# A change to a kernel

A Trainium2 kernel in raw Bass. Each change is traced through the code before it is run; then its result is given, and at the end why.

## The inputs

From the reference program:

~~~python
kernel_name = 'mk_decoder_preln_d2_seqx_r4_7da46f'
~~~

The reference program's inputs, by name, type and shape:

~~~text
x: float32 [2, 1024, 256]
ctx_1024: float32 [2, 154, 256]
mask_BxSxS2_bk1: bool [2, 1024, 154]
L0_attn_Wq: float32 [256, 512]
L0_attn_Wk: float32 [256, 1024]
L0_attn_Wv: float32 [256, 512]
L0_attn_Wb: float32 [256, 8]
L0_attn_Wa: float32 [256, 4]
L0_attn_Wg: float32 [256, 256]
L0_attn_Wo: float32 [256, 256]
L0_attn_A_log: float32 [4]
L0_attn_dt_bias: float32 [4]
L0_attn_wq_conv: float32 [512, 4]
L0_attn_wk_conv: float32 [1024, 4]
L0_attn_wv_conv: float32 [512, 4]
L0_attn_o_norm_weight: float32 [64]
L0_xattn_Wq: float32 [1024, 256]
L0_xattn_bq: float32 [1024]
L0_xattn_Wkv: float32 [2048, 256]
L0_xattn_bkv: float32 [2048]
L0_xattn_Wo: float32 [256, 1024]
L0_xattn_bo: float32 [256]
L0_ffn_Wg: float32 [256, 8]
L0_ffn_W1: float32 [8, 256, 1024]
L0_ffn_b1: float32 [8, 1024]
L0_ffn_W2: float32 [8, 1024, 256]
L0_ffn_b2: float32 [8, 256]
L1_attn_Wqkv: float32 [768, 256]
L1_attn_Wproj: float32 [256, 256]
L1_attn_bproj: float32 [256]
L1_xattn_Wq: float32 [256, 256]
L1_xattn_bq: float32 [256]
L1_xattn_Wk: float32 [256, 256]
L1_xattn_bk: float32 [256]
L1_xattn_Wv: float32 [256, 256]
L1_xattn_bv: float32 [256]
L1_xattn_Wo: float32 [256, 256]
L1_xattn_bo: float32 [256]
L1_ffn_gate_w: float32 [32, 256]
L1_ffn_gate_bias: float32 [32]
L1_ffn_expert_gate: float32 [32, 128, 256]
L1_ffn_expert_up: float32 [32, 128, 256]
L1_ffn_expert_down: float32 [32, 256, 128]
L1_ffn_shared_gate: float32 [256, 256]
L1_ffn_shared_up: float32 [256, 256]
L1_ffn_shared_down: float32 [256, 256]
~~~

## The kernel

This version passes the check below. Parts that the changes do not touch are left out, as marked.

~~~python
from contextlib import ExitStack
import numpy as np
import concourse.bass as bass
from concourse import mybir
F32 = mybir.dt.float32
F32R = mybir.dt.float32r
BF16 = mybir.dt.bfloat16
I32 = mybir.dt.int32
U8 = mybir.dt.uint8
ALU = mybir.AluOpType
ACT = mybir.ActivationFunctionType
AX = mybir.AxisListType.X
P = 128
B, T, D = 2, 1024, 256
NT = B * T // P
TB = T // P
KD = D // P
S2 = 154
HALF = S2 // 2
# ... lines 20 to 22 left out
R = P // B
CT = R // NH
NC = T // CT
NB = 8
BT_ = T // NB
CB = BT_ // CT
NCH = (H * DK + NH * H * DK + NH * H * DV) // P
LEVELS = [1, 2, 4, 8, 16, 32]
XH, XD = 16, 64
NE0, FF, CAP = 8, 1024, 512
DIGIT = 3
AH, AD, WIN = 16, 16, 128
NE1, TOPK, NG, TOPG, FI, RSCALE = 32, 8, 4, 2, 128, 2.5
NSH = 2
# ... lines 37 to 64 left out
    at, n = {}, 0
    for k, a in c.items():
        at[k] = (n, a.shape[1])
# ... lines 68 to 79 left out
class Count:
    def __init__(self, sem):
        self.sem, self.n, self.at = sem, 0, {}
    def mark(self, *step):
        self.n += 1
        self.at[step] = self.n
class Bank:
    def __init__(self, ap, filled, emptied):
        self.ap, self.filled, self.emptied, self.n, self.at = ap, filled, emptied, 0, {}
    def turn(self, *step):
        self.n += 1
        self.at[step] = self.n
class Engine:
    def __init__(self, e, own):
        self.e, self.own, self.n, self.known = e, own, 0, {}
    def wait_ge(self, sem, value):
        if value > self.known.get(id(sem), 0):
            self.e.wait_ge(sem, value)
            self.known[id(sem)] = value
# ... lines 99 to 105 left out
def program(nc, a, out, stages="ABCDEF"):
    _, at, _, _ = constant_arrays()
    with ExitStack() as ctx:
        def sem(name):
            return ctx.enter_context(nc.semaphore(name))
        def sb(name, shape, dt=F32, ctx=ctx):
            return ctx.enter_context(nc.sbuf_tensor(name, shape, dt))
# ... lines 113 to 115 left out
        X = sb("X", [P, NT, D])
# ... lines 117 to 124 left out
        wa = sb("wa", [P, 8192])
        XT = sb("XT", [P, KD, B * T])
        ctxT, b_bk, c_wg = sb("ctxT", [P, KD, B * S2]), sb("b_bk", [P, XH * XD // P]), sb("c_wg", [P, KD, 32])
        around_c = ctx.enter_context(ExitStack())
        wb = sb("wb", [P, 8192], ctx=around_c)
# ... lines 130 to 135 left out
        x_back = [sem(f"x_back{i}") for i in range(NT // 2)]
        x_in = [sem(f"x_in{i}") for i in range(4)]
        x_done = {}
# ... lines 139 to 145 stand in the diff
                tiles = slice(i * NT // 4, (i + 1) * NT // 4)
                y.e.dma_start(X[:, tiles, :], a["x"].rearrange("b (t p) d -> p (b t) d", p=P)[:, tiles, :]).then_inc(x_in[i], 16)
            load_x(0)
# ... lines 149 to 154 left out
        def weight_view(name, w, lo, part=P):
            k, n = a[name].shape[0] // part, a[name].shape[1]
            return w[0:part, lo:lo + k * n].rearrange("p (k n) -> p k n", k=k), lo + k * n
        def by_rows(name, part=P):
            return a[name].rearrange("(k p) n -> p k n", p=part)
# ... lines 160 to 162 left out
        def fence(e, k):
# ... lines 164 to 167 left out
            else:
                for done, value in x_done[stages[stages.index(k) - 1]]:
                    e.wait_ge(done, value)
# ... lines 171 to 192 left out
        def ln_filled(e, k, n2):
            e.wait_ge(ln_home[k, n2].filled, ln_home[k, n2].at["ln", k, n2])
        def ln_emptied(e, k, n2):
            e.wait_ge(ln_home[k, n2].emptied, ln_home[k, n2].at["ln", k, n2])
        def out_emptied(e, k, n):
            e.wait_ge(out_home[k, n].emptied, out_home[k, n].at[k, "out", n])
        def place_of(k, n2):
            return ln_places.index((k, n2)) % 2
        def ln_dve(v, s):
            what, k, n2 = s
            tiles = (2 * n2, 2 * n2 + 1)
            if what == "stat":
                for n in tiles:
                    v.step(v.e.bn_stats(stats[:, n, :], X[:, n, :]))
# ... lines 207 to 209 left out
                i.then_inc(ln_var.sem, 1)
            elif what == "norm":
                i = ln_places.index((k, n2))
# ... lines 213 to 219 stand in the diff
                                          ALU.subtract, ALU.mult)
                i.then_inc(xn_ready.sem, 1)
        def ln_pool(g, s):
# ... lines 223 to 229 left out
        def ln_pe(t, s):
            _, k, n2 = s
            b = ln_home[k, n2]
            t.wait_ge(ident_in, 16)
            t.wait_ge(xn_ready.sem, xn_ready.at[k, n2])
            t.wait_ge(b.emptied, b.at["ln", k, n2] - 1)
# ... lines 236 to 240 left out
        def ln_act(c, s):
# ... lines 242 to 244 left out
            c.e.activation(XT[:, :, n2 * 2 * P:(n2 + 1) * 2 * P], b.ap.rearrange("p (k c) -> p k c", k=KD),
                           ACT.Copy).then_inc(b.emptied, 1)
        def stage_a(sx):
            t_ = lambda name, shape, dt=F32: sb("a_" + name, shape, dt, ctx=sx)
            wqkv, lo = weight_view("a_wqkv", wa, 0)
            wba, lo = weight_view("a_wba", wa, lo)
            wg, lo = weight_view("a_wg", wa, lo)
            wo, lo = weight_view("a_wo", wa, lo)
            spare = {"wa": [wa, lo], "wb": [wb, 0]}
            def place(home, *shape):
                w, first = spare[home]
# ... lines 256 to 345 left out
            for t in range(-2, NC + 4):
                C, A_, B_ = t, t + 1, t + 2
# ... lines 348 to 457 left out
            last = ("conv", NB - 1, tiles[-1])
# ... lines 459 to 468 left out
            def sync(y):
# ... lines 470 to 478 left out
                for n in range(NB):
                    part = slice(n * CB * H, (n + 1) * CB * H)
# ... lines 481 to 492 left out
            def tensor(t):
                for s in order:
# ... lines 495 to 509 left out
                    elif what == "z":
# ... lines 511 to 514 left out
                        for c in range(CP):
                            for j in range(KD):
                                for bb in range(B):
                                    first = bb * T + c * R
# ... lines 519 to 690 left out
            def vector(v):
                par = const("par")
                for s in order:
# ... lines 694 to 699 left out
                    if what == "conv":
                        _, n, c = s
                        A_ = acc_of(n, c)
# ... lines 703 to 711 left out
                    elif what == "gates":
# ... lines 713 to 728 left out
                        else:
# ... lines 730 to 739 left out
                            first, second = (by_parity(eKd)[both(q)] for q in range(B))
# ... lines 741 to 746 left out
                    elif what == "small":
                        n = s[1]
                        cs = slice(n * CB, (n + 1) * CB)
                        C = cn[:, n % 2]
# ... lines 751 to 983 left out
                        g_.e.tensor_tensor(e_, e_, const("after").unsqueeze(1).broadcast_to([P, CB * H, R]),
                                           ALU.add).then_inc(shifted.sem, 1)
# ... lines 986 to 1029 left out
        def stage_b(sx):
            t_ = lambda name, shape, dt=F32: sb("b_" + name, shape, dt, ctx=sx)
            MT, QB, NPB = XH * XD // P, 2 * P, 4
            U = NT * XH // 4
            bq, bk = t_("bq", [P, MT]), b_bk
# ... lines 1035 to 1064 stand in the diff
                    order += [("out", n)] + [("stat", "C", n // 2)] * (n % 2)
                for what, first in (("norm", 12), ("ln", 13)):
                    n2 = (u - first) // 8
                    order += [(what, "C", n2)] * ((u - first) % 8 == 0 and 0 <= n2 < NT // 2 - 1)
            at, turns = {}, 0
            for s in order:
                k = ("B",) + s
                what = s[0]
# ... lines 1073 to 1080 stand in the diff
                        biased.mark(s[1])
                    continue
                if what == "score":
                    max_ready.mark(s[1])
# ... lines 1085 to 1088 left out
                if what == "key":
                    i = s[1] % 4
                else:
                    i = 4 + turns % 4
# ... lines 1093 to 1105 stand in the diff
            emptied = lambda e, *s: e.wait_ge(at[s].emptied, at[s].at[("B",) + s])
            free = lambda e, *s: e.wait_ge(at[s].emptied, at[s].at[("B",) + s] - 1)
            rows = lambda par: slice(par * XD, (par + 1) * XD)
            pair = lambda ap: ap[:, 0:2 * S2].rearrange("p (h n) -> p h n", h=2)
# ... lines 1110 to 1116 left out
            def sync(y):
                y.e.dma_start(ctxT[:, :, :], a["ctxT"].rearrange("(k p) n -> p k n", p=P)).then_inc(k_in, 16)
                y.e.dma_start(bk[:, :], a["b_bk"]).then_inc(k_in, 16)
                for used, value in wqkv_used:
                    y.wait_ge(used, value)
                y.e.dma_start(wk, by_rows("b_wk")).then_inc(k_in, 16)
                y.e.dma_start(wv, by_rows("b_wv")).then_inc(v_in, 16)
                fence(y, "B")
                y.e.dma_start(bv[:, :], on_all("b_bv")).then_inc(v_in, 16)
                y.e.dma_start(wq, by_rows("b_wq")).then_inc(q_in, 16)
# ... lines 1127 to 1132 stand in the diff
                    if what == "key":
                        m = s[1]
                        t.wait_ge(k_in, 48)
                        free(t, *s)
# ... lines 1137 to 1140 left out
                    elif what == "ln":
                        ln_pe(t, s)
                    elif what == "value":
                        _, bb, hf, n = s
                        first = bb * S2 + hf * HALF
                        t.wait_ge(v_in, 32)
                        free(t, *s)
                        for j in range(KD):
                            i = t.e.matmul(b.ap[0:HALF, :], ctxT[:, j, first:first + HALF], wv[:, j, n * 512:(n + 1) * 512],
                                           start=j == 0, stop=j == KD - 1, skip_group_check=True)
# ... lines 1151 to 1162 stand in the diff
                        n, q = unit(u)
                        bb = n // TB
                        emptied(t, "query", n // 2, 2 * q)
                        emptied(t, "query", n // 2, 2 * q + 1)
                        for m in range(MT - 4, MT):
# ... lines 1168 to 1170 left out
                        for j in range(2):
                            for par in range(2):
                                m, r = 2 * q + j, rows(par)
                                i = t.e.matmul(pair(b[par].ap)[:, j, :], Q[n // 2 % 2][r, m, n % 2 * P:(n % 2 + 1) * P],
                                               KT[r, m, bb * S2:(bb + 1) * S2], start=True, stop=True,
                                               tile_position=(par * XD, 0), skip_group_check=True)
                                if j:
                                    i.then_inc(b[par].filled, 1)
                    elif what == "turn":
                        _, u, par = s
                        t.wait_ge(scaled.sem, scaled.at[u,])
# ... lines 1182 to 1186 left out
                    elif what == "mix":
                        u = s[1]
                        n, q = unit(u)
                        emptied(t, "turn", u, 0)
                        emptied(t, "turn", u, 1)
                        for w in (2, 3):
                            emptied(t, "value", 1, w // 2, w % 2)
                        free(t, *s)
                        for j in range(2):
                            for hf in range(2):
                                for par in range(2):
                                    i = t.e.matmul(b.ap[rows(par), j * P:(j + 1) * P], V[:, n // TB, hf, 4 * q + 2 * j + par, :],
                                                   PT[2 * (u % 2) + par][:, j, hf, :], start=hf == 0, stop=hf == 1,
                                                   tile_position=(0, par * XD), skip_group_check=True)
                        i.then_inc(b.filled, 1)
                    elif what == "out":
# ... lines 1203 to 1212 stand in the diff
                for s in order:
                    what, b = s[0], at.get(s)
                    if what in ("stat", "norm"):
                        if s[1] == "C" and what == "stat":
# ... lines 1217 to 1222 stand in the diff
                    elif what == "value":
                        _, bb, hf, n = s
                        v.wait_ge(v_in, 32)
                        filled(v, *s)
                        v.e.tensor_tensor(V[:, bb, hf, n * 8:(n + 1) * 8, 0:XD],
                                          b.ap[0:HALF, :].rearrange("p (h d) -> p h d", d=XD),
                                          bv[0:HALF, n * 512:(n + 1) * 512].rearrange("p (h d) -> p h d", d=XD),
                                          ALU.add).then_inc(b.emptied, 1)
                    elif what == "score":
# ... lines 1232 to 1237 left out
                        i.then_inc(max_ready.sem, 1)
                    elif what == "scale":
                        u = s[1]
                        if u >= NPB:
                            v.wait_ge(scaled.sem, scaled.at[u - NPB,])
                        scores_emptied(v, u)
                        v.e.reciprocal(rec[:, u % NPB], total[:, u % NPB]).then_inc(inverted.sem, 1)
                    elif what == "turn":
                        _, u, par = s
                        if u > 1:
# ... lines 1248 to 1253 stand in the diff
                        filled(v, *s)
                        v.e.tensor_tensor(X[:, n, :], X[:, n, :], b.ap[:, 0:D], ALU.add).then_inc(b.emptied, 1)
            def scalar(c):
                fence(c, "B")
                c.wait_ge(k_in, 48)
                for s in order:
                    what, b = s[0], at.get(s)
                    if what == "key":
# ... lines 1262 to 1269 stand in the diff
                        filled(c, *s)
                        if n2 > 1:
                            scores_filled(c, 8 * (n2 - 1) - 1)
                        c.e.activation(Q[n2 % 2][:, m, :], b.ap[:, 0:QB], ACT.Identity, bias=bq[:, m:m + 1],
                                       scale=XD ** -0.5).then_inc(b.emptied, 1)
                    elif what == "exp":
                        u = s[1]
                        if u >= NPB:
                            filled(c, "turn", u - NPB, 1)
                            c.wait_ge(inverted.sem, inverted.at[u - NPB,])
                        c.wait_ge(max_ready.sem, max_ready.at[u,])
                        for par in range(2):
                            half = at["score", u][par]
                            for j in range(2):
                                i = c.e.activation(Pm[u % NPB][:, par, j, :], pair(half.ap)[:, j, :], ACT.Exp,
                                                   bias=mx[:, u % NPB, par, j:j + 1], accum_out=total[:, u % NPB, par, j:j + 1])
                            i.then_inc(half.emptied, 1)
                    elif what == "mix":
                        u = s[1]
                        n, q = unit(u)
# ... lines 1290 to 1302 stand in the diff
                        p_ = Pm[u % NPB][:].rearrange("p a b n -> p (a b) n")
                        g.e.tensor_tensor(p_, p_, bc(rec[:, u % NPB].rearrange("p a b -> p (a b)"), S2),
                                          ALU.mult).then_inc(scaled.sem, 1)
                    elif s[0] == "bias":
                        n2 = s[1]
                        g.wait_ge(q_in, 64)
                        g.wait_ge(xn_ready.sem, xn_ready.at["B", n2])
                        both = X[:, 2 * n2:2 * n2 + 2, :]
                        g.e.tensor_tensor(both, both, bo[:, :].unsqueeze(1).broadcast_to([P, 2, D]), ALU.add).then_inc(biased.sem, 1)
            return tensor, vector, scalar, gpsimd, sync
        def stage_c(sx):
# ... lines 1314 to 1320 left out
            NU, NW, NR, FH, HW = 4 * NE0, 4, 8, FT // 4, 1024
            raw = [wa[:, i * HW:(i + 1) * HW] for i in range(NR)]
            wp = [t_(f"wp{i}", [P, 2, HW], F32R) for i in range(NW)]
            whole = lambda part: part.bitcast(F32)
# ... lines 1325 to 1348 left out
            v_in, g_in, x_out, iota_ready = weights_in["C"], sem("c_router_in"), sem("c_x_out"), sem("c_iota_ready")
            wt_in = [sem(f"c_expert_in{i}") for i in range(NR)]
# ... lines 1351 to 1354 left out
            counted, tied, chosen, coded, index_ready, weighed, high_done, split_done, ex_high, used, low_done, hidden, turned, listed = (
                Count(sem("c_" + n)) for n in names)
# ... lines 1357 to 1421 left out
            filled = lambda e, *s: e.wait_ge(at[s].filled, at[s].at[("C",) + s])
            emptied = lambda e, *s: e.wait_ge(at[s].emptied, at[s].at[("C",) + s])
            free = lambda e, *s: e.wait_ge(at[s].emptied, at[s].at[("C",) + s] - 1)
            down_filled = lambda e, e_, half: e.wait_ge(banks[3 + half].filled, banks[3 + half].at["C", "down", e_])
            down_emptied = lambda e, e_, half: e.wait_ge(banks[3 + half].emptied, banks[3 + half].at["C", "down", e_])
            def fetch(y, u):
                e_, cols = u // 4, slice(u % 4 * FF // 4, (u % 4 + 1) * FF // 4)
                y.e.dma_start(w1(raw[u % NR]), a["c_w1"][e_][:, cols].rearrange("(k p) n -> p k n", p=P)).then_inc(wt_in[u % NR], 16)
                y.e.dma_start(w2(raw[u % NR]), a["c_w2"][e_][cols, :].rearrange("(f p) n -> p f n", p=P)).then_inc(wt_in[u % NR], 16)
# ... lines 1431 to 1436 left out
            def split(e, u):
                done = split_done if on_pool(u) else low_done
                e.wait_ge(done.sem, done.at[u,])
# ... lines 1440 to 1450 stand in the diff
                    out_emptied(y, "B", 2 * n2 + 1)
                    y.e.dma_start(dram(summed, n2), X[:, 2 * n2:2 * n2 + 2, :]).then_inc(x_out, 16)
                    y.wait_ge(xn_ready.sem, xn_ready.at["C", n2])
                    y.e.dma_start(dram(normed, n2), xn[:, place_of("C", n2)]).then_inc(stored[place_of("C", n2)], 16)
# ... lines 1455 to 1458 left out
                for u in range(NR, NU):
                    split(y, u - NR)
                    fetch(y, u)
                y.wait_ge(scattered, 16 * SB * NE0)
                for n2 in range(NT // 2):
                    y.e.dma_start(X[:, 2 * n2:2 * n2 + 2, :], dram(summed, n2)).then_inc(x_back[n2], 16)
            def three(t, out_, lhsT, rhs, first, last):
                for n, (x, y) in enumerate(((1, 0), (0, 1), (0, 0))):
                    i = t.e.matmul(out_, lhsT[x], rhs[y], start=first and n == 0, stop=last and n == 2, skip_group_check=True)
                return i
            def tensor(t):
                for s in order:
# ... lines 1471 to 1476 left out
                    if what == "down":
# ... lines 1478 to 1480 left out
                        for m in range(SB):
                            half = banks[3 + m // 2]
                            if f == 0 and m % 2 == 0:
                                t.wait_ge(half.emptied, half.at["C", "down", e_] - 1)
                            cols = slice(m * P, (m + 1) * P)
# ... lines 1486 to 1534 left out
                    elif what == "up":
# ... lines 1536 to 1541 left out
                        cols = slice(f % FH * P, (f % FH + 1) * P)
# ... lines 1543 to 1546 left out
            def rank(v, b):
                part = lambda lo: b.ap[:, lo:lo + P].rearrange("p (e n) -> p e n", e=NE0)
# ... lines 1549 to 1553 left out
            def vector(v):
                fence(v, "C")
                for s in order:
# ... lines 1557 to 1626 left out
                    elif what == "split" and not on_pool(s[1]):
                        u = s[1]
                        v.wait_ge(high_done.sem, high_done.at[u,])
                        v.e.tensor_tensor(wp[u % NW][:, 1], raw[u % NR], whole(wp[u % NW][:, 0]),
                                          ALU.subtract).then_inc(low_done.sem, 1)
                    elif what == "turn":
                        _, e_, m = s
                        v.wait_ge(ex_high.sem, ex_high.at[e_, m])
                        cols = slice(m * P, (m + 2) * P)
                        v.e.tensor_tensor(exT[e_ % 2][:, 1, :, cols], b.ap.rearrange("p (k c) -> p k c", k=KD),
                                          whole(exT[e_ % 2][:, 0, :, cols]), ALU.subtract).then_inc(b.emptied, 1)
                    elif what == "up":
# ... lines 1639 to 1643 left out
                        v.e.tensor_tensor(hp[j % NH_][:, 1], b.ap, whole(hp[j % NH_][:, 0]), ALU.subtract).then_inc(b.emptied, 1)
# ... lines 1645 to 1659 left out
            def scalar(c):
                fence(c, "C")
                for s in order:
# ... lines 1663 to 1665 left out
                    elif what == "logits":
                        filled(c, *s)
                        c.e.activation(ST[:, :], b.ap, ACT.Exp, scale=-1.0).then_inc(b.emptied, 1)
                    elif what == "split":
                        u = s[1]
                        c.wait_ge(wt_in[u % NR], 32 * (u // NR + 1))
                        if u >= NW:
                            down_part(c, last_part(u - NW))
                        c.e.activation(wp[u % NW][:, 0], raw[u % NR], ACT.Copy).then_inc(high_done.sem, 1)
                    elif what == "turn":
# ... lines 1676 to 1680 left out
                        c.e.activation(exT[e_ % 2][:, 0, :, m * P:(m + 2) * P], b.ap.rearrange("p (k c) -> p k c", k=KD),
                                       ACT.Copy).then_inc(ex_high.sem, 1)
                    elif what == "up":
# ... lines 1684 to 1690 left out
                        c.e.activation(b.ap, b.ap, ACT.Gelu, bias=b1[:, j:j + 1]).then_inc(hidden.sem, 1)
            def gpsimd(g):
# ... lines 1693 to 1697 left out
                for s in order:
                    if s[0] == "flip":
# ... lines 1700 to 1703 left out
                        g.step(g.e.tensor_tensor(rest[:], S[:], info[:, :, :, 2], ALU.subtract)); g.settle()
                        g.step(g.e.tensor_copy(info[:, :, :, 3], rest[:])); g.settle()
                        g.step(g.e.tensor_tensor(rest[:], rest[:], info[:, :, :, 3], ALU.subtract)); g.settle()
                        g.e.tensor_copy(info[:, :, :, 4], rest[:]).then_inc(listed.sem, 1)
                    elif s[0] == "split" and on_pool(s[1]):
                        u = s[1]
                        g.wait_ge(high_done.sem, high_done.at[u,])
                        g.e.tensor_tensor(wp[u % NW][:, 1], raw[u % NR], whole(wp[u % NW][:, 0]),
                                          ALU.subtract).then_inc(split_done.sem, 1)
                    elif s[0] == "pick":
# ... lines 1714 to 1720 stand in the diff
                        for m in range(SB):
                            g.e.indirect_dma_start(ex[e_ % 2][:, m, :], None, normed,
                                                   bass.IndirectOffsetOnAxis(idx[:, e_, m:m + 1], 0),
# ... lines 1724 to 1736 left out
        def stage_d(sx):
# ... lines 1738 to 1740 left out
            wqkv, lo = weight_view("d_wqkv", wd, 0)
            wo, lo = weight_view("d_wo", wd, lo)
# ... lines 1743 to 1749 left out
            raw, rot = t_("raw", [P, 2 * D]), t_("rot", [P, 2 * D])
# ... lines 1751 to 1754 left out
            AOT = [t_(f"AOT{i}", [P, KD, P]) for i in range(2)]
            w_in = weights_in["D"]
            cleared, window_ready = sem("d_cleared"), sem("d_window_ready")
            max_ready, rotated, biased = (Count(sem("d_" + n)) for n in ("max_ready", "rotated", "biased"))
# ... lines 1759 to 1816 left out
            of = lambda g, r: (g % 2) * 4 + r
# ... lines 1818 to 1820 left out
            def tensor(t):
                for s in order:
# ... lines 1823 to 1829 left out
                    if what in ("project", "values"):
                        n = s[1]
                        lo, hi = (0, 2 * D) if what == "project" else (2 * D, 3 * D)
# ... lines 1833 to 1903 left out
            def vector(v):
                v.wait_ge(const_in, 48)
                fence(v, "D")
                for s in order:
# ... lines 1908 to 1917 left out
                    elif what == "score":
                        _, g, r = s
                        lo = P if len(tiles(g // 2)) == 1 else 0
# ... lines 1921 to 1924 left out
                    elif what == "turn" and s[2] > 1:
                        _, g, r = s
                        lo = P if len(tiles(g // 2)) == 1 else 0
# ... lines 1928 to 1954 left out
            def scalar(c):
                fence(c, "D")
                for s in order:
# ... lines 1958 to 1976 left out
                    elif what == "keys" and s[2] == 0:
# ... lines 1978 to 1982 left out
                        c.e.activation(QT[:, :, n % 3, :], b.ap.rearrange("p (m c) -> p m c", m=NQ4), ACT.Copy,
                                       scale=AD ** -0.5).then_inc(b.emptied, 1)
                    elif what == "exp":
                        _, g, r = s
                        b = at["score", g, r]
                        lo = P if len(tiles(g // 2)) == 1 else 0
# ... lines 1989 to 1991 left out
                        for j in range(2):
                            i = c.e.activation(Pm[of(g, r)][:, j, lo:], pair(b.ap)[:, j, lo:], ACT.Exp,
                                               bias=mx[:, of(g, r), j:j + 1])
                        i.then_inc(b.emptied, 1)
                    elif what == "turn" and s[2] < 2:
                        _, g, r = s
                        lo = P if len(tiles(g // 2)) == 1 else 0
# ... lines 1999 to 2053 left out
                        g.wait_ge(xn_ready.sem, xn_ready.at["D", n2])
# ... lines 2055 to 2057 left out
        def stage_e(sx):
            t_ = lambda name, shape, dt=F32: sb("e_" + name, shape, dt, ctx=sx)
            MT, NPB = AH * 32 // P, 8
            G = 2 * NT
            wq, lo = weight_view("e_wq", wb, 0)
            wk, lo = weight_view("e_wk", wb, lo)
            wv, lo = weight_view("e_wv", wb, lo)
            wo, lo = weight_view("e_wo", wb, lo)
# ... lines 2066 to 2075 left out
            AOT = [t_(f"AOT{i}", [P, KD, P]) for i in range(2)]
# ... lines 2077 to 2275 left out
            def scalar(c):
                fence(c, "E")
                c.wait_ge(w_in, 144)
                for s in order:
                    what, b = s[0], at.get(s)
                    if what == "key":
                        filled(c, *s)
                        c.e.activation(KT[:, s[1], :], b.ap[:, 0:B * S2], ACT.Identity,
                                       bias=bk[:, s[1]:s[1] + 1]).then_inc(b.emptied, 1)
                    elif what == "ln":
                        ln_act(c, s)
                    elif what == "query":
# ... lines 2288 to 2293 left out
                        c.e.activation(Q[n4 % 2][:, m, :], b.ap, ACT.Identity, bias=bq[:, m:m + 1],
                                       scale=sc).then_inc(b.emptied, 1)
# ... lines 2296 to 2336 left out
        def stage_f(sx):
            t_ = lambda name, shape, dt=F32: sb("f_" + name, shape, dt, ctx=sx)
            NEX, NR, NQ = NE1 + NSH, 5, NT // 4
# ... lines 2340 to 2342 left out
            XH, XL = (t_(name, [P, KD, B * T], F32R) for name in ("XH", "XL"))
            Wp = [t_(f"wp{i}", [P, 2, 3 * D], F32R) for i in range(2)]
            whole = lambda part: part.bitcast(F32)
# ... lines 2346 to 2356 left out
            high_done, split_done, x_high, x_low, high_ready, parts_ready = (
# ... lines 2358 to 2409 left out
            def fetch(y, j):
                e_ = expert[j]
                y.e.dma_start(wr[j % NR][:, 0:2 * D].rearrange("p (k n) -> p k n", k=4),
                              a["f_gu"][e_].rearrange("(k p) n -> p k n", p=P)).then_inc(wr_in[j % NR], 16)
                y.e.dma_start(wr[j % NR][:, 2 * D:3 * D], a["f_d"][e_]).then_inc(wr_in[j % NR], 16)
# ... lines 2415 to 2423 left out
            def three(t, out_, lhsT, rhs, k, nk):
                for n, (x, y) in enumerate(((1, 0), (0, 1), (0, 0))):
                    i = t.e.matmul(out_, lhsT[x], rhs[y], start=n == 0 and k == 0, stop=n == 2 and k == nk - 1,
                                   skip_group_check=True)
                return i
            def tensor(t):
                for s in order:
# ... lines 2431 to 2449 left out
                    elif what == "up":
# ... lines 2451 to 2456 left out
                        for b, lo in zip(pair(p), (0, D)):
                            t.wait_ge(b.emptied, b.at["F", "up", p] - 1)
                            for k in range(KD):
                                cols = slice(lo + k * FI, lo + (k + 1) * FI)
                                i = three(t, b.ap, (wp[:, 0, cols], wp[:, 1, cols]), (XH[:, k, tok], XL[:, k, tok]), k, KD)
                            i.then_inc(b.filled, 1)
                    elif what == "down":
# ... lines 2464 to 2467 left out
                        for m in range(2):
                            cols = slice((2 * half + m) * P, (2 * half + m + 1) * P)
# ... lines 2470 to 2522 left out
            def vector(v):
                fence(v, "F")
                for s in order:
# ... lines 2526 to 2528 left out
                    elif what == "high":
                        tok = slice(s[1] * 4 * P, (s[1] + 1) * 4 * P)
                        v.wait_ge(x_high.sem, x_high.at[s[1],])
                        v.e.tensor_tensor(XL[:, :, tok], XT[:, :, tok], whole(XH[:, :, tok]), ALU.subtract).then_inc(x_low.sem, 1)
                    elif what == "route":
                        route(v, s[1])
                    elif what == "up":
# ... lines 2536 to 2545 left out
                        v.e.tensor_tensor(hp[i][:, 1], hid[i][:, :], whole(hp[i][:, 0]), ALU.subtract).then_inc(parts_ready.sem, 1)
                    elif what == "down":
# ... lines 2548 to 2552 left out
                        for m in range(2):
                            n = p % 4 * 4 + 2 * half + m
                            part = b.ap[:, m * D:(m + 1) * D]
# ... lines 2556 to 2560 left out
            def scalar(c):
                fence(c, "F")
                for s in order:
                    what, b = s[0], at.get(s)
                    if what == "split":
                        j = s[1]
                        c.wait_ge(wr_in[j % NR], 32 * (j // NR + 1))
# ... lines 2568 to 2570 left out
                        c.e.activation(Wp[j % 2][:, 0], wr[j % NR], ACT.Copy).then_inc(high_done.sem, 1)
                    elif what == "ln":
                        ln_act(c, s)
                    elif what == "high":
# ... lines 2575 to 2577 left out
                        c.e.activation(XH[:, :, tok], XT[:, :, tok], ACT.Copy).then_inc(x_high.sem, 1)
                    elif what == "logits":
                        filled(c, *s)
                        c.e.activation(ST[:, :], b.ap, ACT.Exp, scale=-1.0).then_inc(b.emptied, 1)
                    elif what == "up":
# ... lines 2583 to 2593 left out
                        c.e.activation(hp[i][:, 0], hid[i][:, :], ACT.Copy).then_inc(high_ready.sem, 1)
            def gpsimd(g):
                fence(g, "F")
                for s in order:
                    if s[0] == "stat":
                        ln_pool(g, s)
                    if s[0] != "split":
                        continue
                    j = s[1]
                    g.wait_ge(high_done.sem, high_done.at[j,])
                    g.e.tensor_tensor(Wp[j % 2][:, 1], wr[j % NR], whole(Wp[j % 2][:, 0]), ALU.subtract).then_inc(split_done.sem, 1)
            return tensor, vector, scalar, gpsimd, sync
# ... lines 2606 to 2612 stand in the diff
            elif k == "D":
                wb = sb("wb_d", [P, 3072], ctx=around_c)
                ahead = {"mask8": sb("e_mask8", [P, NT, S2], U8, around_c), "keep": sb("e_keep", [P, NT, S2], F32, around_c),
                         "bq": sb("e_bq", [P, AH * 32 // P], F32, around_c), "bk": sb("e_bk", [P, AH * 32 // P], F32, around_c),
                         "bv": sb("e_bv", [P, D], F32, around_c), "bo": sb("e_bo", [P, D], F32, around_c),
                         "in": weights_in["E"], "keep_ready": sem("e_keep_ready")}
            with ExitStack() as sx:
                parts.append(stage[k](sx))
# ... lines 2621 to 2623 left out
        def _(e):
            t = Engine(e, own["pe"])
            for part in parts:
# ... lines 2627 to 2643 left out
        def _(e):
# ... lines 2645 to 2648 left out
            for done, value in x_done[stages[-1]]:
                y.wait_ge(done, value)
            for n in range(NT):
                e.dma_start(out.rearrange("b (t p) d -> p (b t) d", p=P)[:, n, :], X[:, n, :]).then_inc(out_written, 16)
            e.wait_ge(out_written, 16 * NT)
def lay_out(i):
    f = np.ascontiguousarray
    wide, _, masks, small = constant_arrays()
# ... lines 2657 to 2663 left out
    cols = lambda v: v.reshape(-1, P).T
# ... lines 2665 to 2704 left out
~~~

## The check

Each version is built for the chip and then run in the instruction-level simulator with its race detector on. The run must end, and the outputs must be finite and agree with the reference within bounds. A version can fail by a data race, a semaphore race, a deadlock, NaN or inf, wrong values, a read of memory that it has not written, or a refusal by the build. The simulator fills memory that was never written with NaN and refuses most reads of bytes that still belong to an earlier tile. The race detector takes semaphore waits and drains, with what follows from them, as order. Queue order serves between TensorE's matmuls and transposes, except in the row-tile case below; on another engine it does not order a compute instruction's write after an earlier compute instruction's read, whatever the distance. It also counts as data races, when nothing orders them, two engines on one PSUM bank and 32-partition quadrant, reads included; two matmuls from different row tiles of one tiling mode into one bank and quadrant; and two Pool instructions in which different Q7 cores both read or both write the same 16 partitions, the cores being counted from each operand's start partition. A wait on an engine's compute instruction covers its earlier compute instructions. Most reads of SBUF or PSUM bytes last written under another tensor's name are refused, padding included.

## Change 1, to the kernel above

~~~diff
--- before.py
+++ after.py
@@ -139,7 +139,7 @@
         ln_var, ln_rstd, xn_ready = (Count(sem(n)) for n in ("ln_var", "ln_rstd", "xn_ready"))
         ln_home, ln_places, out_home = {}, [], {}
         stored = [sem(f"normed_out{i}") for i in range(2)]
-        wqkv_used, values_used = [], []
+        wqkv_used, values_used, b_split = [], [], []
         weights_in = {k: sem(f"weights_{k}_in") for k in stages if k != "F"}
         def load_constants(y):
             def load_x(i):
@@ -213,7 +213,7 @@
                 if i > 1:
                     ln_filled(v, *ln_places[i - 2])
                     if ln_places[i - 2][0] == "C":
-                        v.wait_ge(stored[i % 2], 16 * (ln_places[i - 2][1] // 2 + 1))
+                        v.wait_ge(stored[i % 2], 16 * sum(stage_ == "C" for stage_, _ in ln_places[i % 2:i - 1:2]))
                 v.wait_ge(ln_rstd.sem, ln_rstd.at[k, n2])
                 for m, n in enumerate(tiles):
                     i = v.e.tensor_scalar(xn[:, place_of(k, n2), m, :], X[:, n, :], mv[:, n, 0:1], rs[:, 1, n:n + 1],
@@ -1035,30 +1035,38 @@
             bv, bo = t_("bv", [P, XH * XD]), t_("bo", [P, D])
             wk, lo = weight_view("b_wk", wa, 0)
             wv, lo = weight_view("b_wv", wa, lo)
-            wq, lo = weight_view("b_wq", wb, 0)
-            wo, lo = weight_view("b_wo", wb, lo)
+            wqh, wql = (t_(n, [P, KD, XH * XD], F32R) for n in ("wqh", "wql"))
+            woh, wol = (t_(n, [P, MT, D], F32R) for n in ("woh", "wol"))
+            wq, lo = weight_view("b_wq", wa, lo)
+            wo, lo = weight_view("b_wo", wa, lo)
+            XH_, XL_ = ([t_(f"X{n}{i}", [P, KD, QB], F32R) for i in range(2)] for n in "HL")
+            whole = lambda part: part.bitcast(F32)
             KT = t_("KT", [P, MT, B * S2])
             V = t_("V", [HALF, B, 2, XH, XD])
             Q = [t_(f"Q{i}", [P, MT, QB]) for i in range(2)]
             Pm = [t_(f"P{i}", [P, 2, 2, S2]) for i in range(NPB)]
             PT = [t_(f"PT{i}", [HALF, 2, 2, P]) for i in range(NPB)]
             mx, total, rec = (t_(n, [P, NPB, 2, 2]) for n in ("mx", "total", "rec"))
-            AOT = [t_(f"AOT{i}", [P, MT, P]) for i in range(2)]
+            AOTh, AOTl = ([t_(f"AOT{n}{i}", [P, MT, P], F32R) for i in range(2)] for n in "hl")
             k_in, v_in, q_in = sem("b_keys_in"), sem("b_values_in"), weights_in["B"]
             bq_scaled = sem("b_bq_scaled")
-            max_ready, inverted, scaled, biased = (Count(sem("b_" + n)) for n in ("max_ready", "inverted", "scaled", "biased"))
+            max_ready, inverted, scaled, biased, w_high, w_low, out_high, x_high = (
+                Count(sem("b_" + n)) for n in ("max_ready", "inverted", "scaled", "biased", "w_high", "w_low", "out_high", "x_high"))
+            pieces = [tuple(w[:, :, i * QB:(i + 1) * QB] for w in (wq, wqh, wql)) for i in range(4)]
+            pieces += [tuple(w[:, 2 * i:2 * i + 2, :] for w in (wo, woh, wol)) for i in range(4)]
             unit = lambda u: (u // 4, u % 4)
             order = [("key", m) for m in range(MT)]
             order += [("stat", "B", i) for i in range(NT // 2)] + [("norm", "B", 0), ("ln", "B", 0), ("norm", "B", 1)]
             for i in range(MT):
-                order += [("value", i // 4, i // 2 % 2, i % 2)] + [("ln", "B", i + 1)] * (i + 1 < NT // 2)
-                order += [("norm", "B", i + 2)] * (i + 2 < NT // 2) + [("query", 0, i)]
+                order += [("value", i // 4, i // 2 % 2, i % 2)] + [("ln", "B", i + 1)] * (i < 1)
+                order += [("split", i), ("norm", "B", i + 2)][:1 + (i < 1)] + [("query", 0, i)]
             for u in range(U + 5):
                 n2, m = u // 8, u % 8
                 order += [("score", u)] * (u < U) + [("exp", u - 1)] * (0 <= u - 1 < U)
                 order += [("turn", u - 2, par) for par in range(2)] * (0 <= u - 2 < U) + [("scale", u - 1)] * (0 <= u - 1 < U)
                 order += [("mix", u - 3)] * (0 <= u - 3 < U)
                 order += [("query", n2 + 1, m)] * (n2 + 1 < NT // 2)
+                order += [("norm", "B", n2 + 2)] * (m == 3 and 0 < n2 < NT // 2 - 2) + [("ln", "B", n2 + 2)] * (m == 4 and n2 < NT // 2 - 2)
                 order += [("bias", n2)] * (m == 0 and n2 < NT // 2)
                 if u % 4 == 3 and u > 4:
                     n = (u - 4) // 4
@@ -1073,8 +1081,11 @@
                 if what in ("stat", "norm"):
                     plan_ln(s)
                     continue
-                if what in ("exp", "scale", "bias"):
-                    if what == "scale":
+                if what in ("exp", "scale", "bias", "split"):
+                    if what == "split":
+                        w_high.mark(s[1])
+                        w_low.mark(s[1])
+                    elif what == "scale":
                         inverted.mark(s[1])
                         scaled.mark(s[1])
                     elif what == "bias":
@@ -1093,13 +1104,18 @@
                     turns += 1
                 if what == "ln":
                     plan_ln(s, banks[i])
+                    if s[1] == "B":
+                        x_high.mark(s[2])
                     continue
                 banks[i].turn(*k)
                 at[s] = banks[i]
+                if what == "mix":
+                    out_high.mark(s[1])
                 if what == "out":
                     out_home["B", s[1]] = banks[i]
             s = ("value", 1, 1, 1)
             values_used.append((at[s].filled, at[s].at[("B",) + s]))
+            b_split.append((w_low.sem, w_low.at[7,]))
             last = at["out", NT - 1]
             x_done["B"] = [(last.emptied, last.at["B", "out", NT - 1])]
             filled = lambda e, *s: e.wait_ge(at[s].filled, at[s].at[("B",) + s])
@@ -1127,6 +1143,10 @@
                 y.e.dma_start(bq[:, :], a["b_bq"]).then_inc(q_in, 16)
                 y.e.dma_start(wo, by_rows("b_wo")).then_inc(q_in, 16)
                 y.e.dma_start(bo[:, :], on_all("b_bo")).then_inc(q_in, 16)
+            def three(t, out_, lhsT, rhs, first, last):
+                for n, (x, y) in enumerate(((1, 0), (0, 1), (0, 0))):
+                    i = t.e.matmul(out_, lhsT[x], rhs[y], start=first and n == 0, stop=last and n == 2, skip_group_check=True)
+                return i
             def tensor(t):
                 for s in order:
                     what, b = s[0], at.get(s)
@@ -1151,12 +1171,13 @@
                         i.then_inc(b.filled, 1)
                     elif what == "query":
                         _, n2, m = s
-                        t.wait_ge(q_in, 64)
+                        t.wait_ge(w_low.sem, w_low.at[m // 2,])
                         ln_emptied(t, "B", n2)
                         free(t, *s)
+                        cols, x = slice(m * P, (m + 1) * P), [part[n2 % 2] for part in (XH_, XL_)]
                         for j in range(KD):
-                            i = t.e.matmul(b.ap[:, 0:QB], wq[:, j, m * P:(m + 1) * P], XT[:, j, n2 * QB:(n2 + 1) * QB],
-                                           start=j == 0, stop=j == KD - 1, skip_group_check=True)
+                            i = three(t, b.ap[:, 0:QB], (wqh[:, j, cols], wql[:, j, cols]), [part[:, j, :] for part in x],
+                                      j == 0, j == KD - 1)
                         i.then_inc(b.filled, 1)
                     elif what == "score":
                         u = s[1]
@@ -1203,10 +1224,11 @@
                         n = s[1]
                         for q in range(4):
                             emptied(t, "mix", 4 * n + q)
+                        t.wait_ge(w_low.sem, w_low.at[7,])
                         free(t, *s)
                         for m in range(MT):
-                            i = t.e.matmul(b.ap[:, 0:D], AOT[n % 2][:, m, :], wo[:, m, :], start=m == 0, stop=m == MT - 1,
-                                           skip_group_check=True)
+                            i = three(t, b.ap[:, 0:D], (AOTh[n % 2][:, m, :], AOTl[n % 2][:, m, :]), (woh[:, m, :], wol[:, m, :]),
+                                      m == 0, m == MT - 1)
                         i.then_inc(b.filled, 1)
             def vector(v):
                 fence(v, "B")
@@ -1217,6 +1239,12 @@
                             emptied(v, "out", 2 * s[2])
                             emptied(v, "out", 2 * s[2] + 1)
                         ln_dve(v, s)
+                    elif s[:2] == ("ln", "B"):
+                        n2 = s[2]
+                        home = ln_home["B", n2]
+                        v.wait_ge(x_high.sem, x_high.at[n2,])
+                        v.e.tensor_tensor(XL_[n2 % 2][:, :, :], home.ap.rearrange("p (k c) -> p k c", k=KD),
+                                          whole(XH_[n2 % 2][:, :, :]), ALU.subtract).then_inc(home.emptied, 1)
                     elif s == ("query", 0, 0):
                         v.wait_ge(q_in, 64)
                         v.e.tensor_scalar(bq[:, :], bq[:, :], XD ** -0.5, None, ALU.mult).then_inc(bq_scaled, 1)
@@ -1248,6 +1276,13 @@
                             filled(v, "mix", u - 2)
                         filled(v, *s)
                         v.e.tensor_copy(PT[2 * (u % 2) + par][:], square(b.ap)).then_inc(b.emptied, 1)
+                    elif what == "mix":
+                        u = s[1]
+                        n, q = unit(u)
+                        part = slice(2 * q, 2 * q + 2)
+                        v.wait_ge(out_high.sem, out_high.at[u,])
+                        v.e.tensor_tensor(AOTl[n % 2][:, part, :], b.ap[:, 0:2 * P].rearrange("p (m c) -> p m c", m=2),
+                                          whole(AOTh[n % 2][:, part, :]), ALU.subtract).then_inc(b.emptied, 1)
                     elif what == "out":
                         n = s[1]
                         v.wait_ge(biased.sem, biased.at[n // 2,])
@@ -1262,8 +1297,19 @@
                         filled(c, *s)
                         c.e.activation(KT[:, s[1], :], b.ap[:, 0:B * S2], ACT.Identity,
                                        bias=bk[:, s[1]:s[1] + 1]).then_inc(b.emptied, 1)
+                    elif s[:2] == ("ln", "B"):
+                        n2 = s[2]
+                        ln_filled(c, "B", n2)
+                        if n2 > 1:
+                            filled(c, "query", n2 - 2, MT - 1)
+                        c.e.activation(XH_[n2 % 2][:, :, :], ln_home["B", n2].ap.rearrange("p (k c) -> p k c", k=KD),
+                                       ACT.Copy).then_inc(x_high.sem, 1)
                     elif what == "ln":
                         ln_act(c, s)
+                    elif what == "split":
+                        raw, high, low = pieces[s[1]]
+                        c.wait_ge(q_in, 64)
+                        c.e.activation(high, raw, ACT.Copy).then_inc(w_high.sem, 1)
                     elif what == "query":
                         _, n2, m = s
                         c.wait_ge(bq_scaled, 1)
@@ -1290,13 +1336,17 @@
                         if n > 1:
                             filled(c, "out", n - 2)
                         filled(c, *s)
-                        c.e.activation(AOT[n % 2][:, 2 * q:2 * q + 2, :], b.ap[:, 0:2 * P].rearrange("p (m c) -> p m c", m=2),
-                                       ACT.Copy).then_inc(b.emptied, 1)
+                        c.e.activation(AOTh[n % 2][:, 2 * q:2 * q + 2, :], b.ap[:, 0:2 * P].rearrange("p (m c) -> p m c", m=2),
+                                       ACT.Copy).then_inc(out_high.sem, 1)
             def gpsimd(g):
                 fence(g, "B")
                 for s in order:
                     if s[0] == "stat":
                         ln_pool(g, s)
+                    elif s[0] == "split":
+                        raw, high, low = pieces[s[1]]
+                        g.wait_ge(w_high.sem, w_high.at[s[1],])
+                        g.e.tensor_tensor(low, raw, whole(high), ALU.subtract).then_inc(w_low.sem, 1)
                     elif s[0] == "scale":
                         u = s[1]
                         g.wait_ge(inverted.sem, inverted.at[u,])
@@ -1440,11 +1490,9 @@
             last_part = lambda u: (u + 1) * FH - 1
             def sync(y):
                 y.e.dma_start(wg[:, :, :], by_rows("c_wg")).then_inc(g_in, 16)
-                for u in range(NR // 2, NR):
-                    fetch(y, u)
-                for u in range(NR // 2):
-                    for values, count in values_used:
-                        y.wait_ge(values, count)
+                for u in range(NR):
+                    for used_, count in (values_used if u < NR // 2 else b_split):
+                        y.wait_ge(used_, count)
                     fetch(y, u)
                 for n2 in range(NT // 2):
                     out_emptied(y, "B", 2 * n2)
@@ -1714,7 +1762,7 @@
                         e_ = s[1]
                         g.wait_ge(index_ready.sem, index_ready.at[e_,])
                         for i in range(2):
-                            g.wait_ge(stored[i], 16 * (NT // 4))
+                            g.wait_ge(stored[i], 16 * sum(place_of("C", n2) == i for n2 in range(NT // 2)))
                         if e_ > 1:
                             filled(g, "turn", e_ - 2, 0)
                             filled(g, "turn", e_ - 2, 2)
@@ -2606,7 +2654,7 @@
         stage = {"A": stage_a, "B": stage_b, "C": stage_c, "D": stage_d, "E": stage_e, "F": stage_f}
         parts = []
         for k in stages:
-            if k in "CF":
+            if k in "BCF":
                 around_c.close()
             if k == "C":
                 wd = sb("wd", [P, KD * 4 * D], ctx=around_c)
~~~

### Trace

1. The hunks in order.
   - `b_split` list added.
   - `ln_dve`: the count waited on `stored[i % 2]` is now a sum over `ln_places`.
   - Stage B: `wq`, `wo` move from `wb` into `wa`. New F32R `wqh/wql/woh/wol`, `XH_/XL_`, `AOTh/AOTl`; new counts `w_high, w_low, out_high, x_high`; eight `pieces`. B's norms and lns are spread over the unit loop.
   - Planning: marks for split, ln, mix; `b_split` filled.
   - `three` added; query and out use it.
   - DVE gains the ln B and mix subtractions. ACT writes the high parts. Pool gains split.
   - Stage C sync: waits before `fetch`.
   - `pick`: new `stored` counts.
   - `around_c` also closes at B.

2. Memory homes. In `wa`, wk, wv, wq and wo take 2048 words each (KD·1024, KD·1024, KD·1024, MT·256), ending exactly at 8192. wq and wo are loaded after `fence(y, "B")`, so stage A's use of `wa` is over. wk and wv keep the `wqkv_used` waits. Closing `around_c` at B hands wb's bytes to B's tensors. Printed DMAs ahead of the fence write only ctxT, b_bk and `wa`; ACT, DVE and Pool begin with `fence`. Lines 130 to 135 are left out, so any other tenant of `around_c` is not visible.

3. Space. Split weights 32 KiB, X parts 8, AOT 16 instead of 8, minus wb's 32: B grows by a net 16 KiB. Printed B tensors are roughly 120 KiB, and X, wa, XT, ctxT about 66.5. That is near 187 of about 208 KiB usable (the Trainium skill's SBUF page). Constants, xn and stats are partly left out, so the total cannot be formed; about 20 KiB remains for them.

4. Does the new order cover every B norm and ln? NT//2 = 8. Norms 0, 1 come first and norm 2 at i=0. Then m==3 with n2 = 1..5 gives norms 3..7 at u = 11, 19, 27, 35, 43. The lns: 0 first, 1 at i=0, then m==4 with n2 = 0..5 gives 2..7 at u = 4, 12, ..., 44. The slice `[:1 + (i < 1)]` gives split for all eight i, and norm only at i=0. Query (n2+1, m) starts at u = 8·n2 and needs ln n2+1, issued at u = 8·n2−4 at the latest. Complete.

5. Norm places. C norms sit at u = 12, 20, ..., 60, so `ln_places` runs, after stage A's eight norms, B0 B1 B2 B3 C0 B4 C1 B5 C2 B6 C3 B7 C4 C5 C6, then C7 in stage C. Places: C0..C4 and C6 in place 0 (indices 12, 14, 16, 18, 20, 22), C5 and C7 in place 1 (21, 23). At i=14 the slice `ln_places[0:13:2]` ends with B0, B2, C0: wait 16, right. At i=22 it holds C0..C4: wait 80, right. At i=23, `[1:22:2]` has C5 only: 16, right. At i=24 (the first later norm) place 0 has six: 96. `pick` waits for 96 and 32, the same six and two. Can two stores be in flight on one semaphore? Each place's next norm waits for the previous C store, and its DMA waits for `xn_ready`; no.

6. Can those norms deadlock? Norm B4 (i=13, u=19) waits ln B3 filled, issued u=12. C1 (u=20) waits ln C0 (u=13) and C0's store. That store needs sync past B's loads, `values_used`, `b_split` and out 1 emptied (u=11). C3 (u=36) waits for C2's store, whose sync iteration needs out 5, at u=27. C4 (u=44) waits for C3's store, behind out 7 (u=35). C5 (u=52) waits ln B7 (u=44). All precede.

7. mv and rs under later norms. C stat n2 comes at u = 8·n2+11; B norm n2 was at 8·n2−13 or sooner. DVE's C stat waits `emptied(v, "out", 2 * s[2])`, a wait on its own later increment, which covers the earlier norm's reads. Pool's bias waits `xn_ready.at["B", n2]` before altering X. At bias n2 (u=8·n2) that norm is already issued. Closed.

8. Weight split. ACT waits `q_in` 64 (wq, bq, wo, bo all landed), writes high and increments `w_high`. Pool waits `w_high.at[s[1],]`, reads raw and high, writes low. PE query m waits `w_low.at[m // 2,]`: piece i spans columns 256i..256i+255, which holds chunk m=2i and 2i+1. At i=1, query(0,1) needs piece 0; at i=7, query(0,7) needs piece 3. The out matmul waits `w_low.at[7,]`, covering woh and wol. Are the operands legal? Pool touches SBUF only, and both PE operands are F32R.

9. XH_/XL_. ACT: `ln_filled`, and for n2>1 `filled(c, "query", n2 - 2, MT - 1)`, then writes XH_[n2 % 2]. DVE waits `x_high`, reads PSUM and XH_, writes XL_, increments `home.emptied`. The PSUM page says that even two reads by different engines in one bank collide; here DVE's read follows ACT's completion. PE's query waits `ln_emptied`, so both parts are ready. For ln B2 (u=4), query(0,7) was issued before the unit loop; for B3 (u=12), query(1,7) was at u=7. No cycle. XL_'s overwrite inherits ACT's wait through `x_high`.

10. Does anyone still read XT for B? The only printed B reader was query, now on XH_/XL_. XT's C columns are still written by `ln_act` for C. Its lines 242 to 244 are left out.

11. AOT parts. ACT waits `filled(c, "out", n - 2)` for n>1, writes AOTh, increments `out_high`; DVE waits it, writes AOTl, increments the bank's `emptied`. PE's out waits all four mixes emptied, which implies both parts. DVE reaches mix u−3 after score u, turn u−2 and scale u−1. None of these needs a PE instruction beyond turn u−2 of the same iteration, so a later turn waiting for this bank is served. Last trip: mix 63 at u=66, out 15 at u=67, consistent. `emptied` still rises once per turn: ACT no longer increments it for mix or ln B.

12. `three` sums low·high, high·low, high·high. `start` is true only for j or m = 0 with n = 0, so one first_mm opens each group. Other groups do not share the bank, since `free` precedes. Shapes: lhsT [128,128], rhs [128,256], output 256 columns. For out, AOT [128,128] with wo [128,256].

13. Stage C prefetch. raw[0..3] covers wk and wv and waits `values_used`; raw[4..7] covers wq and wo and waits `w_low` 7. Pool's last low implies ACT's last high, and both readers are done. The pieces are the only readers of wq and wo now. Closed.

14. Handover. `x_done["B"]` is the last out's emptied on DVE. It follows PE's out, hence ACT's and DVE's last mix writes, and Pool's scaled and biased work. Later tensors over B's bytes are written behind that fence, or in sync lines after `out_emptied`.

15. Weighing. No printed line shows a race, a missing wait or a cycle. The riskiest new access is DVE's XL_ write with its PSUM read, closed by `v.wait_ge(x_high.sem, x_high.at[n2,])` together with ACT's wait on query n2−2. What remains is the unseen part of the space total and of `around_c`. The forecast is a pass.

Verdict before the run: it passes the check (chance of passing: 82 in 100).

### Result

The version passed the check. It also gave the right result on a Trainium2 chip.

## Why change 1 passed

A near version deadlocked:

~~~text
DeadlockException: Deadlock detected!
simulate(): machine quiescent with 35 timeline(s) still parked — deadlock:
  core 0 I-10267: parked on SemWait { wait: SyncWait { sync_type: semaphore, id: 195, ant_name: Some("c_gathered0"), wait_mode: sem_ge_imm, wait_value: Some(64), wait_reg: None }, receive_overhead_ns: 29 }
  core 0 I-24063: parked on SemWait { wait: SyncWait { sync_type: semaphore, id: 206, ant_name: Some("c_ex_high"), wait_mode: sem_ge_imm, wait_value: Some(1), wait_reg: None }, receive_overhead_ns: 7 }
[cut]
~~~

From that version to this one:

~~~diff
--- before.py
+++ after.py
@@ -214,5 +214,5 @@
                     ln_filled(v, *ln_places[i - 2])
                     if ln_places[i - 2][0] == "C":
-                        v.wait_ge(stored[i % 2], 16 * sum(of == "C" for of, _ in ln_places[i % 2:i - 1:2]))
+                        v.wait_ge(stored[i % 2], 16 * sum(stage_ == "C" for stage_, _ in ln_places[i % 2:i - 1:2]))
                 v.wait_ge(ln_rstd.sem, ln_rstd.at[k, n2])
                 for m, n in enumerate(tiles):
@@ -1763,5 +1763,5 @@
                         g.wait_ge(index_ready.sem, index_ready.at[e_,])
                         for i in range(2):
-                            g.wait_ge(stored[i], 16 * (NT // 4))
+                            g.wait_ge(stored[i], 16 * sum(place_of("C", n2) == i for n2 in range(NT // 2)))
                         if e_ > 1:
                             filled(g, "turn", e_ - 2, 0)
~~~

The change moves B's later norms among C's, which was the easiest place for it to break. The B and C part of `ln_places` becomes B0 B1 B2 B3 C0 B4 C1 B5 C2 B6 C3 B7 C4 C5 C6 C7, if C7 is planned last, in a line left out. By index parity, place 0 then holds six C stores (C0 to C4, C6) and place 1 two (C5, C7). Their DMAs add 16 each to `stored[place_of("C", n2)]`, so the totals are 96 and 32.

The passing code's `pick` counts `place_of("C", n2) == i`, and so waits for exactly 96 and 32. The near version kept `16 * (NT // 4)`, which is 64 on both semaphores. `stored[1]` ends at 32, so Pool stops before the first gather. The message fits: one instruction waits for `c_gathered0` at 64, another for `c_ex_high` at 1, both downstream of the gathers. The cut part likely holds the Pool wait itself. The other differing line only renames a loop variable.

The rule comes from the code: a wait must ask for the increments that its slot has received by the point it guards, and never for more than the slot can ever receive. In `ln_dve` the old `ln_places[i - 2][1] // 2 + 1` would ask 16 at i = 16, where C0 and C1 in place 0 need 32. That version was not run.

The trace in hindsight. The forecast was right. Step 5 decided it: it recounted places, totals 96 and 32, and matched them to `pick`. Step 6 rightly cleared the norms of a cycle. Step 5 took C7's position from a line left out. Steps 2, 3 and 10 rested on left-out tenants of `around_c`, constants and the head of `ln_act`. The result settles the doubts the trace left open: B's tensors fit, and nothing unseen in `around_c` or in readers of XT broke the run.

To carry over. When a change reorders work that shares alternating slots, list the slot of every item again and recount each wait on a per-slot semaphore, waits in later stages included, against the increments that slot really gets.
